# Convolution stack, gated attention and a bit-pattern expert lookup, sixteen batches

A Trainium2 kernel in raw Bass, and a series of changes to it. Each change is traced through the code, then its result is given.

After a prologue of nine dilated convolution blocks, a projection to `H` and layer-norm statistics, the kernel software-pipelines 16 batches. In step s, batch s+1 is projected (stage P), batch s attends (A), batch s-1 finishes attention and forms its bits (F), batch s-2 runs table lookups (X), and batch s-3 is unpacked and stored (Y). The tensor, scalar and vector engines walk the same `PLAN` of six groups with two halves. The two PSUM banks of `work` serve as a ring whose fills count in `work_full` and whose releases count in `work_act` or `work_dve`; the class `Ring` computes these counts. The steps in which all stages are on are partly rolled into a hardware loop of two steps per turn, and hand-written semaphore counts order all engines.

## The inputs

The reference program's inputs, by name, type and shape:

~~~text
x: float32 [16, 4, 375]
L0_tok_conv_w: float32 [9, 4, 4, 3]
L0_tok_conv_b: float32 [9, 4]
L0_tok_bn_gamma: float32 [9, 4]
L0_tok_bn_beta: float32 [9, 4]
L0_tok_bn_mean: float32 [9, 4]
L0_tok_bn_var: float32 [9, 4]
L0_tok_out_w: float32 [64, 4, 1]
L0_tok_out_b: float32 [64]
L0_attn_ln_gamma: float32 [64]
L0_attn_ln_beta: float32 [64]
L0_attn_W_qkv: float32 [768, 64]
L0_attn_W_gate: float32 [256, 64]
L0_attn_b_gate: float32 [256]
L0_attn_W_final: float32 [64, 256]
L0_attn_b_final: float32 [64]
L0_ffn_weight: float32 [1, 8, 64, 64]
L0_ffn_proj_w: float32 [8, 64]
L0_ffn_proj_b: float32 [8]
L0_ffn_scale: float32 [1, 1, 64]
~~~

## The kernel

This version passes the check below.

~~~python
from contextlib import ExitStack
import concourse.bass as bass
from concourse import mybir
F32 = mybir.dt.float32
F16 = mybir.dt.float16
ALU = mybir.AluOpType
ACT = mybir.ActivationFunctionType
AX = mybir.AxisListType
B, CH, N = 16, 4, 375
BLOCKS, TAPS = 9, 3
C = 64
HEADS, D = 8, 32
INNER = HEADS * D
TP, TT = 125, 3
TPAD = TP + 1
HG = 2
E, PATTERNS = 8, 256
PAIRS = C // 2
LOOKS = PAIRS // 2
EPS = 1e-5
SCALE = float(D) ** -0.5
BASE = 256.0
ROUND = 1.5 * 2.0 ** 23
BC = B * CH
CUT = 188
GROUPS = HG * TT
NEG = -1
PLAN = [
    [["tokT", "R3", "look0"], ["q0", "k0", "sum"]],
    [["q1", "k1"], ["final", "look1", "look2"]],
    [["gate0", "look3"], ["gate1", "look4", "v01"]],
    [["v2", "look5", "R0", "look6"], ["sgnT", "look7", "look8"]],
    [["look9", "R1", "look10"], ["logit", "look11", "look12"]],
    [["one0", "look13", "R2"], ["one1", "look14", "look15"]],
]
STAGE = {"tokT": "P", "q0": "P", "q1": "P", "k0": "P", "k1": "P", "gate0": "P", "gate1": "P",
         "v01": "P", "v2": "P", "final": "F", "sgnT": "F", "logit": "F", "one0": "F", "one1": "F",
         "R0": "X", "R1": "X", "R2": "X", "R3": "Y", "sum": "Y"}
STAGE.update({f"look{i}": "X" for i in range(LOOKS)})
FREED_BY_ACT = {"gate0", "gate1", "sgnT", "one0", "one1", "v01", "v2"}
def uses_of(stages):
    return [n for g in PLAN for h in g for n in h if STAGE[n] in stages and n[0] != "R"]
class Ring:
    def __init__(self, stages, used, by_act, by_dve, even, before):
        self.names, self.used, self.by_act, self.by_dve, self.even = uses_of(stages), used, by_act, by_dve, even
        self.before = before
    def bank(self, name):
        return (self.names.index(name) + self.even) % 2
    def filled(self, name):
        return self.used + self.names.index(name) + 1
    def freed(self, name):
        i = self.names.index(name)
        act = name in FREED_BY_ACT
        n = sum((x in FREED_BY_ACT) == act for x in self.names[:i + 1])
        return (self.by_act if act else self.by_dve) + n
    def previous(self, name):
        i = self.names.index(name)
        if i >= 2:
            p = self.names[i - 2]
            return p in FREED_BY_ACT, self.freed(p)
        back = (self.before + self.names)[:2 + i] if len(self.before) == 2 else None
        if back is None:
            hist = self.before + self.names[:i]
            if len(hist) < 2:
                return None
            p = hist[-2]
        else:
            p = back[i]
        act = p in FREED_BY_ACT
        later = self.before[self.before.index(p) + 1:]
        n = sum((x in FREED_BY_ACT) == act for x in later)
        return act, (self.by_act if act else self.by_dve) - n
def build(nc, x, conv_w, conv_p, out_w, ln_g, ln_b, w_in, gate_b, w_fin, fin_b, experts, proj_w, proj_b,
          scale, c_ident, c_sel, c_sum, c_pat, c_score, c_bias, out):
    with ExitStack() as ctx:
        def sb(name, shape, dt=F32):
            return ctx.enter_context(nc.sbuf_tensor(name, shape, dt))
        def psum(name, shape, dt=F32):
            return ctx.enter_context(nc.psum_tensor(name, shape, dt))
        def sem(name):
            return ctx.enter_context(nc.semaphore(name))
        scores = psum("scores", [128, 2, 2, 512])
        attend = psum("attend", [128, 512])
        packed = psum("packed", [128, 512])
        work = psum("work", [128, 2, 512])
        cw = sb("cw", [BC, BLOCKS * TAPS, BC])
        cp = sb("cp", [128, 5, BLOCKS])
        bn_s = sb("bn_s", [BC, BLOCKS])
        bn_t = sb("bn_t", [BC, BLOCKS])
        ow = sb("ow", [BC + 1, B * C])
        lng = sb("lng", [TP, C])
        lnb = sb("lnb", [TP, C])
        finb = sb("finb", [TP, C])
        scl = sb("scl", [TP, C])
        w32 = sb("w32", [128, 4 * INNER])
        wh = sb("wh", [128, 4 * INNER], F16)
        wl = sb("wl", [128, 4 * INNER], F16)
        gb = sb("gb", [128, HG])
        gbh = sb("gbh", [128, HG])
        wf = sb("wf", [128, HG, C])
        wfh = sb("wfh", [128, HG, C])
        ex = sb("ex", [E, 2, PAIRS * C])
        pw32 = sb("pw32", [128, E])
        pwh = sb("pwh", [128, E], F16)
        pwl = sb("pwl", [128, E], F16)
        pb = sb("pb", [E, 1])
        ident = sb("ident", [128, 128], F16)
        sel = sb("sel", [128, LOOKS, PAIRS], F16)
        sums = sb("sums", [128, PAIRS])
        pat = sb("pat", [E, PATTERNS])
        score = sb("score", [E, PATTERNS], F16)
        sbias = sb("sbias", [128, 2])
        half = sb("half", [128, 48])
        xa = [sb(f"xa{i}", [BC + 1, N]) for i in range(2)]
        xt = sb("xt", [BC, N])
        hr = sb("hr", [BC, N])
        H = sb("H", [TP, B, TT, C])
        cen = sb("cen", [TP, B, TT, C])
        sq = sb("sq", [TP, B, TT, C])
        stat = sb("stat", [TP, 6, B, TT])
        sg = sb("sg", [128, 2, 2, PAIRS * C], F16)
        table = sb("table", [128, 2, PAIRS * C], F16)
        zn = sb("zn", [TP, 2, TT, C])
        tmp = sb("tmp", [TP, TT, C])
        zsp = [sb(f"zsp{i}", [TP, 2, TT, 2, C], F16) for i in range(2)]
        znT = sb("znT", [128, 2, N], F16)
        qk = sb("qk", [128, 4, HG, N], F16)
        stack = [sb(f"stack{i}", [128, 2, 4, HG, N], F16) for i in range(2)]
        vv = [sb(f"vv{i}", [TP, TT, INNER]) for i in range(2)]
        gate = [sb(f"gate{i}", [128, HG, N]) for i in range(2)]
        mx = sb("mx", [TP, 2, 4])
        probs = sb("probs", [TP, 2, 4, N])
        rs = sb("rs", [TP, 2, 4])
        ri = sb("ri", [TP, 2, 4])
        vn = sb("vn", [TP, 2, 4, D])
        att = sb("att", [128, HG, N])
        x3 = [sb(f"x3_{i}", [TP, TT, C]) for i in range(2)]
        c3 = sb("c3", [TP, TT, C])
        q3 = sb("q3", [TP, TT, C])
        z3 = sb("z3", [TP, TT, C])
        st3 = sb("st3", [TP, 4, TT])
        zsg = sb("zsg", [TP, 2, TT, 2, C], F16)
        zxT = [sb(f"zxT{i}", [128, 2, N], F16) for i in range(2)]
        bits = sb("bits", [E, N], F16)
        onehot = [sb(f"onehot{i}", [128, 2, N], F16) for i in range(2)]
        prod = sb("prod", [128, 8, N], F16)
        pk = sb("pk", [128, N])
        dig = sb("dig", [TP, TT, PAIRS])
        yy = sb("yy", [TP, TT, PAIRS, 2])
        yo = sb("yo", [TP, TT, C])
        ld_conv, ld_x, ld_ow, ld_ex, ld_w, ld_c = (sem(n) for n in ("ld_conv", "ld_x", "ld_ow", "ld_ex", "ld_w", "ld_c"))
        consts_set = sem("consts_set")
        ones_set = sem("ones_set")
        bn_ready = sem("bn_ready")
        conv_done = sem("conv_done")
        relu_lo, relu_hi = sem("relu_lo"), sem("relu_hi")
        shifted = sem("shifted")
        x_ready = sem("x_ready")
        h_done = sem("h_done")
        h_copied_v, h_copied_a = sem("h_copied_v"), sem("h_copied_a")
        tab_done, sg_ready = sem("tab_done"), sem("sg_ready")
        tab_ready = sem("tab_ready")
        w_pool, w_act, w_ready = sem("wp"), sem("wa"), sem("w_ready")
        ln_v, ln_a, ln_p = sem("ln_v"), sem("ln_a"), sem("ln_p")
        work_full, work_act, work_dve = sem("work_full"), sem("work_act"), sem("work_dve")
        zn_ready, pool_link, dve_link = sem("zn_ready"), sem("pool_link"), sem("dve_link")
        high_ready, stacked = sem("high_ready"), sem("stacked")
        scored, max_ready, exp_done = sem("scored"), sem("max_ready"), sem("exp_done")
        sum_inverse, v_ready, av_done, gated = sem("sum_inverse"), sem("v_ready"), sem("av_done"), sem("gated")
        cen_ready, sq_ready, var_ready, split_ready, sign_ready = (
            sem("cen_ready"), sem("sq_ready"), sem("var_ready"), sem("split_ready"), sem("sign_ready"))
        bits_ready = sem("bits_ready")
        cen_sum, norm_link, out_link = sem("cen_sum"), sem("norm_link"), sem("out_link")
        reduced, pk_copied, digits, y_ready, stored = (
            sem("reduced"), sem("pk_copied"), sem("digits"), sem("y_ready"), sem("stored"))
        block = ctx.enter_context(nc.Block())
        STEPS = B + 3
        LOOP0, LOOP1 = 4, 14
        def stages(s):
            on = {"P": 0 <= s + 1 < B, "F": 0 <= s - 1 < B, "X": 0 <= s - 2 < B, "Y": 0 <= s - 3 < B}
            return "".join(k for k in on if on[k])
        full = uses_of("PFXY")
        per_act = sum(n in FREED_BY_ACT for n in full)
        per_dve = len(full) - per_act
        def run_steps(eng, step):
            used = by_act = by_dve = 0
            before = []
            s = -1
            while s < STEPS:
                st = stages(s)
                names = uses_of(st)
                if s == LOOP0:
                    turns = (LOOP1 - LOOP0) // 2
                    with eng.Fori(0, turns) as j:
                        for k in range(2):
                            ring = Ring(st, j * (2 * len(full)) + (used + k * len(full)),
                                        j * (2 * per_act) + (by_act + k * per_act),
                                        j * (2 * per_dve) + (by_dve + k * per_dve),
                                        (used + k * len(full)) % 2, before[-2:] if k == 0 else names[-2:])
                            step(j * 2 + (s + k), (s + k) % 2, st + "A", ring)
                    used, by_act, by_dve = (used + 2 * turns * len(full), by_act + 2 * turns * per_act,
                                            by_dve + 2 * turns * per_dve)
                    s = LOOP1
                else:
                    step(s, s % 2, st + ("A" if 0 <= s < B else ""),
                         Ring(st, used, by_act, by_dve, used % 2, before[-2:]))
                    used += len(names)
                    by_act += sum(n in FREED_BY_ACT for n in names)
                    by_dve += sum(n not in FREED_BY_ACT for n in names)
                    s += 1
                before = before + names
        def transposed_tiles(bank):
            return work[:, bank, :].bitcast(F16)[:, 0:2 * TT * TPAD].rearrange("p (i n) -> p i n", n=TPAD)[:, :, 0:TP]
        def geq(eng, semaphore, count):
            if not isinstance(count, int) or count > 0:
                eng.wait_ge(semaphore, count)
        @block.sync
        def _(sp):
            sp.dma_start(xa[0][0:BC, :], x).then_inc(ld_x, 16)
            sp.dma_start(cw[:], conv_w).then_inc(ld_conv, 16)
            sp.dma_start(cp[:], conv_p).then_inc(ld_conv, 16)
            sp.dma_start(pat[:], c_pat).then_inc(ld_ex, 16)
            sp.dma_start(ex[:], experts).then_inc(ld_ex, 16)
            sp.dma_start(ow[:], out_w).then_inc(ld_ow, 16)
            for r in range(2):
                sp.dma_start(w32[C * r:C * r + C, :], w_in).then_inc(ld_w, 16)
                sp.dma_start(pw32[C * r:C * r + C, :], proj_w).then_inc(ld_w, 16)
            sp.dma_start(wf[:], w_fin).then_inc(ld_w, 16)
            sp.dma_start(gb[:], gate_b).then_inc(ld_w, 16)
            for dst, src in ((ident, c_ident), (sel, c_sel), (sums, c_sum), (score, c_score), (sbias, c_bias),
                             (pb, proj_b)):
                sp.dma_start(dst[:], src).then_inc(ld_c, 16)
            for dst, src in ((lng, ln_g), (lnb, ln_b), (finb, fin_b), (scl, scale)):
                sp.dma_start(dst[:], src.partition_broadcast(TP)).then_inc(ld_c, 16)
            def step(s, par, st, ring):
                if "Y" in st:
                    dst = out[s - 3:s - 2] if isinstance(s, int) else out[bass.ds(sp.snap(s - 3), 1)]
                    sp.wait_ge(y_ready, s - 3 + 1)
                    sp.dma_start(dst.rearrange("o (p t) c -> (o p) t c", t=TT), yo[:]).then_inc(stored, 16)
                if "P" in st:
                    b = s + 1
                    sp.wait_ge(work_dve, ring.freed("k1"))
                    geq(sp, stacked, 256 * b)
                    for r in range(4):
                        qi, ki = r // 2, 2 + r % 2
                        for h in range(4):
                            sp.dma_start(stack[1 - par][D * r:D * r + D, :, h, :, :],
                                         qk[D * h:D * h + D, qi:ki + 1:ki - qi, :, :]).then_inc(stacked, 16)
            run_steps(sp, step)
            sp.wait_ge(stored, 16 * B)
        @block.tensor
        def _(pe):
            def table_mm(i):
                bank = (attend, packed)[i % 2]
                if i == 0:
                    pe.wait_ge(ld_ex, 32)
                if i >= 2:
                    pe.wait_ge(sg_ready, i - 1)
                hp, dg, ch = i // 8, i // 4 % 2, i % 4
                pe.matmul(bank[:], pat[:, 128 * hp:128 * hp + 128], ex[:, dg, 512 * ch:512 * ch + 512],
                          start=True, stop=True).then_inc(tab_done, 1)
            pe.wait_ge(ld_conv, 32)
            pe.wait_ge(ld_x, 16)
            for n in range(BLOCKS):
                d = 2 ** n
                geq(pe, x_ready, n)
                cur = xa[n % 2]
                cuts = ((0, CUT), (CUT, N))
                spans = [[(k, max(lo, (2 - k) * d), hi) for k in (2, 1, 0) if max(lo, (2 - k) * d) < hi] for lo, hi in cuts]
                for t in range(TAPS):
                    for c in range(2):
                        if t >= len(spans[c]):
                            continue
                        k, lo, hi = spans[c][t]
                        sh = (2 - k) * d
                        mm = pe.matmul(scores[BC * c:BC * c + BC, n % 2, 0, lo - cuts[c][0]:hi - cuts[c][0]],
                                       cw[:, n * TAPS + k, :], cur[0:BC, lo - sh:hi - sh],
                                       start=(t == 0), stop=(t == len(spans[c]) - 1), skip_group_check=True)
                mm.then_inc(conv_done, 1)
                table_mm(n)
            pe.wait_ge(x_ready, BLOCKS)
            pe.wait_ge(ones_set, 2)
            pe.wait_ge(ld_ow, 16)
            for i in range(2 * TT):
                t, bh = i // 2, i % 2
                if i >= 4:
                    pe.wait_ge((h_copied_v, h_copied_a)[i % 2], (i - 4) // 2 + 1)
                pe.matmul(scores[0:TP, i % 4 // 2, i % 2, :], xa[BLOCKS % 2][:, t:N:TT], ow[:, 512 * bh:512 * bh + 512],
                          start=True, stop=True).then_inc(h_done, 1)
            for i in range(BLOCKS, 16):
                table_mm(i)
            pe.wait_ge(w_ready, 1)
            pe.wait_ge(ld_c, 160)
            pe.wait_ge(sg_ready, 16)
            pe.wait_ge(h_copied_v, TT)
            pe.wait_ge(h_copied_a, TT)
            def step(s, par, st, ring):
                nxt = 1 - par
                def open_bank(name):
                    prev = ring.previous(name)
                    if prev:
                        pe.wait_ge(work_act if prev[0] else work_dve, prev[1])
                    return work[:, ring.bank(name), :]
                def tokT():
                    pe.wait_ge(zn_ready, s + 2)
                    o = open_bank("tokT").bitcast(F16)
                    for i in range(2):
                        for t in range(TT):
                            mm = pe.transpose(o[:, TPAD * (TT * i + t):TPAD * (TT * i + t) + TP],
                                              zsp[nxt][:, i, t, :, :].rearrange("p a c -> p (a c)"), ident[0:TP, 0:TP])
                    mm.then_inc(work_full, 1)
                def feature_major(name, col, src):
                    if name == "q0":
                        pe.wait_ge(work_dve, ring.freed("tokT"))
                    o = open_bank(name)
                    pe.matmul(o[:, 0:N], wh[:, col:col + 128], znT[:, src, :], start=True, stop=False)
                    pe.matmul(o[:, 0:N], wl[:, col:col + 128], znT[:, src, :], start=False, stop=True).then_inc(work_full, 1)
                def token_major(name, tiles):
                    o = open_bank(name)
                    for j, t in enumerate(tiles):
                        for w in (wh, wl):
                            mm = pe.matmul(o[0:TP, INNER * j:INNER * j + INNER], znT[:, 1, TP * t:TP * t + TP],
                                           w[:, 2 * INNER:3 * INNER], start=(w is wh), stop=(w is wl))
                    mm.then_inc(work_full, 1)
                def final():
                    pe.wait_ge(gated, 2 * (s - 1) + 2)
                    o = open_bank("final")
                    for t in range(TT):
                        for g in range(HG):
                            mm = pe.matmul(o[0:TP, C * t:C * t + C], att[:, g, TP * t:TP * t + TP], wfh[:, g, :],
                                           start=(g == 0), stop=(g == HG - 1))
                    mm.then_inc(work_full, 1)
                def sgnT():
                    pe.wait_ge(split_ready, s)
                    pe.wait_ge(sign_ready, s)
                    o = open_bank("sgnT").bitcast(F16)
                    for i in range(2):
                        for t in range(TT):
                            mm = pe.transpose(o[:, TPAD * (TT * i + t):TPAD * (TT * i + t) + TP],
                                              zsg[:, i, t, :, :].rearrange("p a c -> p (a c)"), ident[0:TP, 0:TP])
                    mm.then_inc(work_full, 1)
                def logit():
                    pe.wait_ge(work_act, ring.freed("sgnT"))
                    o = open_bank("logit")
                    pe.matmul(o[0:E, 0:N], pwh[:], zxT[nxt][:, 0, :], start=True, stop=False)
                    pe.matmul(o[0:E, 0:N], pwl[:], zxT[nxt][:, 0, :], start=False, stop=True).then_inc(work_full, 1)
                def one(i):
                    if i == 0:
                        pe.wait_ge(work_dve, ring.freed("logit"))
                    o = open_bank(f"one{i}")
                    pe.matmul(o[:, 0:N], score[:, 128 * i:128 * i + 128], bits[:], start=True,
                              stop=True).then_inc(work_full, 1)
                def look(r):
                    o = open_bank(f"look{r}")
                    pe.matmul(o[:, 0:N], table[:, 0, 128 * r:128 * r + 128], onehot[par][:, 0, :], start=True, stop=False)
                    pe.matmul(o[:, 0:N], table[:, 1, 128 * r:128 * r + 128], onehot[par][:, 1, :], start=False,
                              stop=True).then_inc(work_full, 1)
                def reduce(q, b):
                    if q == 0:
                        geq(pe, pk_copied, b)
                    if q < 3:
                        pe.wait_ge(work_dve, ring.freed(f"look{4 * q + 3}"))
                    for c in range(4):
                        r = 4 * q + c
                        mm = pe.matmul(packed[32 * c:32 * c + 32, 0:N], sel[:, r, :], prod[:, r % 8, :],
                                       start=(q == 0), stop=(q == 3), skip_group_check=True)
                    mm.then_inc(reduced, 1)
                def total():
                    pe.wait_ge(pk_copied, s - 2)
                    o = open_bank("sum")
                    for t in range(TT):
                        mm = pe.matmul(o[0:TP, PAIRS * t:PAIRS * t + PAIRS], pk[:, TP * t:TP * t + TP], sums[:],
                                       start=True, stop=True)
                    mm.then_inc(work_full, 1)
                def last_reduce():
                    pe.wait_ge(work_dve, ring.by_dve)
                    reduce(3, s - 3)
                def sum_queries(b, g, slot):
                    pe.wait_ge(v_ready, 6 * b + g + 1)
                    if g % TT == 0:
                        geq(pe, gated, 2 * b + g // TT)
                    for h in range(4):
                        mm = pe.matmul(attend[32 * h:32 * h + 32, 0:N], vn[:, slot, h, :], probs[:, slot, h, :],
                                       start=(g % TT == 0), stop=(g % TT == TT - 1), skip_group_check=True)
                    mm.then_inc(av_done, 1)
                todo = {"tokT": tokT, "q0": lambda: feature_major("q0", 0, 1), "q1": lambda: feature_major("q1", 128, 1),
                        "k0": lambda: feature_major("k0", INNER, 1), "k1": lambda: feature_major("k1", INNER + 128, 1),
                        "gate0": lambda: feature_major("gate0", 3 * INNER, 0),
                        "gate1": lambda: feature_major("gate1", 3 * INNER + 128, 0),
                        "v01": lambda: token_major("v01", (0, 1)), "v2": lambda: token_major("v2", (2,)),
                        "final": final, "sgnT": sgnT, "logit": logit, "one0": lambda: one(0), "one1": lambda: one(1),
                        "R0": lambda: reduce(0, s - 2), "R1": lambda: reduce(1, s - 2), "R2": lambda: reduce(2, s - 2),
                        "R3": last_reduce, "sum": total}
                for r in range(LOOKS):
                    todo[f"look{r}"] = lambda r=r: look(r)
                if "A" in st:
                    pe.wait_ge(stacked, 256 * (s + 1))
                for g in range(GROUPS):
                    hg, t = g // TT, g % TT
                    for p in range(2):
                        if "A" in st:
                            geq(pe, exp_done, 24 * s + 4 * (g - 1) + 2 * p + 2)
                            for h in range(2):
                                mm = pe.matmul(scores[0:TP, p, h, 0:N], stack[par][:, 0, 2 * p + h, hg, TP * t:TP * t + TP],
                                               stack[par][:, 1, 2 * p + h, hg, :], start=True, stop=True)
                            mm.then_inc(scored, 1)
                        for name in PLAN[g][p]:
                            if STAGE[name] in st:
                                todo[name]()
                        if p == 1:
                            if g == 0 and "F" in st:
                                sum_queries(s - 1, 5, 1)
                            if g > 0 and "A" in st:
                                sum_queries(s, g - 1, (g - 1) % 2)
            run_steps(pe, step)
        @block.scalar
        def _(act):
            def table_sign(i):
                act.wait_ge(tab_done, i + 1)
                hp, dg, ch = i // 8, i // 4 % 2, i % 4
                act.activation(sg[:, hp, dg, 512 * ch:512 * ch + 512], (attend, packed)[i % 2][:],
                               ACT.Sign).then_inc(sg_ready, 1)
            act.wait_ge(ld_conv, 32)
            for n in range(BLOCKS):
                act.wait_ge(conv_done, n + 1)
                act.activation(hr[:, CUT:N], scores[BC:2 * BC, n % 2, 0, 0:N - CUT], ACT.Relu,
                               bias=cp[BC:2 * BC, 0, n:n + 1]).then_inc(relu_hi, 1)
                table_sign(n)
            for i in range(1, 2 * TT, 2):
                t, bh = i // 2, i % 2
                act.wait_ge(h_done, i + 1)
                act.activation(H[:, 8 * bh:8 * bh + 8, t, :], scores[0:TP, i % 4 // 2, 1, :].rearrange("p (b c) -> p b c", c=C),
                               ACT.Copy).then_inc(h_copied_a, 1)
            act.wait_ge(ld_w, 96)
            act.activation(wh[:], w32[:], ACT.Copy).then_inc(w_act, 1)
            for i in range(BLOCKS, 16):
                table_sign(i)
            act.wait_ge(ln_v, 2)
            act.activation(sq[:].rearrange("p b t c -> p (b t c)"), cen[:].rearrange("p b t c -> p (b t c)"),
                           ACT.Square).then_inc(ln_a, 1)
            def step(s, par, st, ring):
                nxt = 1 - par
                def high(i):
                    name = ("q0", "q1", "k0", "k1")[i]
                    if name == "q0":
                        geq(act, stacked, 256 * (s + 1))
                    act.wait_ge(work_full, ring.filled(name))
                    act.activation(qk[:, 2 * (i // 2), i % 2, :], work[:, ring.bank(name), 0:N], ACT.Copy,
                                   scale=(-SCALE if i < 2 else 1.0)).then_inc(high_ready, 1)
                def gates(i):
                    name = f"gate{i}"
                    if i == 0:
                        geq(act, gated, 2 * s)
                    act.wait_ge(work_full, ring.filled(name))
                    act.activation(gate[nxt][:, i, :], work[:, ring.bank(name), 0:N], ACT.Tanh, bias=gbh[:, i:i + 1],
                                   scale=0.5).then_inc(work_act, 1)
                def values(name, t, n):
                    if name == "v01":
                        geq(act, v_ready, 6 * s)
                    act.wait_ge(work_full, ring.filled(name))
                    act.activation(vv[nxt][:, t:t + n, :].rearrange("p t c -> p (t c)"),
                                   work[0:TP, ring.bank(name), 0:INNER * n], ACT.Copy).then_inc(work_act, 1)
                def sign():
                    act.wait_ge(cen_ready, s)
                    for r in range(2):
                        a = act.activation(zsg[:, 1, :, r, :], c3[:], ACT.Sign)
                    a.then_inc(sign_ready, 1)
                def transposed():
                    act.wait_ge(work_full, ring.filled("sgnT"))
                    act.activation(zxT[nxt][:].rearrange("p a (t n) -> p (a t) n", t=TT),
                                   transposed_tiles(ring.bank("sgnT")), ACT.Copy).then_inc(work_act, 1)
                def one(i):
                    name = f"one{i}"
                    act.wait_ge(work_full, ring.filled(name))
                    act.activation(onehot[nxt][:, i, :], work[:, ring.bank(name), 0:N], ACT.Relu,
                                   bias=sbias[:, i:i + 1]).then_inc(work_act, 1)
                def copy_packed():
                    act.wait_ge(reduced, 4 * (s - 3) + 4)
                    act.activation(pk[:], packed[:, 0:N], ACT.Copy).then_inc(pk_copied, 1)
                todo = {"q0": lambda: high(0), "q1": lambda: high(1), "k0": lambda: high(2), "k1": lambda: high(3),
                        "gate0": lambda: gates(0), "gate1": lambda: gates(1), "v01": lambda: values("v01", 0, 2),
                        "v2": lambda: values("v2", 2, 1), "sgnT": transposed, "one0": lambda: one(0),
                        "one1": lambda: one(1), "R3": copy_packed}
                for g in range(GROUPS):
                    for p in range(2):
                        if "A" in st:
                            act.wait_ge(max_ready, 12 * s + 2 * g + p + 1)
                            if p == 0:
                                geq(act, av_done, 6 * s + g - 1)
                            for h in range(2):
                                i = 2 * p + h
                                act.activation(probs[:, g % 2, i, :], scores[0:TP, p, h, 0:N], ACT.Exp, scale=-1.0,
                                               bias=mx[:, g % 2, i:i + 1],
                                               accum_out=rs[:, g % 2, i:i + 1]).then_inc(exp_done, 1)
                        for name in PLAN[g][p]:
                            if STAGE[name] in st and name in todo:
                                todo[name]()
                        if g == 2 and p == 0 and "F" in st:
                            sign()
            run_steps(act, step)
        @block.vector
        def _(dve):
            link = [0]
            def then(ins):
                link[0] += 1
                ins.then_inc(dve_link, 1)
                dve.wait_ge(dve_link, link[0])
            for i in range(2):
                dve.memset(xa[i][BC:BC + 1, :], 1.0).then_inc(ones_set, 1)
            dve.wait_ge(ld_conv, 32)
            for n in range(BLOCKS):
                cur, new = xa[n % 2], xa[(n + 1) % 2]
                dve.wait_ge(conv_done, n + 1)
                dve.tensor_scalar(hr[:, 0:CUT], scores[0:BC, n % 2, 0, 0:CUT], cp[0:BC, 0, n:n + 1], 0.0,
                                  ALU.add, ALU.max).then_inc(relu_lo, 1)
                dve.wait_ge(relu_lo, n + 1)
                dve.wait_ge(relu_hi, n + 1)
                dve.wait_ge(shifted, n + 1)
                dve.scalar_tensor_tensor(new[0:BC, :], hr[:], bn_s[:, n:n + 1], xt[:], ALU.mult, ALU.add).then_inc(x_ready, 1)
            for i in range(0, 2 * TT, 2):
                t, bh = i // 2, i % 2
                dve.wait_ge(h_done, i + 1)
                dve.tensor_copy(H[:, 8 * bh:8 * bh + 8, t, :],
                                scores[0:TP, i % 4 // 2, 0, :].rearrange("p (b c) -> p b c", c=C)).then_inc(h_copied_v, 1)
            dve.wait_ge(h_copied_v, TT)
            dve.wait_ge(h_copied_a, TT)
            s1, v1, m1 = stat[:, 0], stat[:, 1], stat[:, 4]
            dve.tensor_reduce(s1, H[:], AX.X, ALU.add).then_inc(ln_v, 1)
            dve.wait_ge(ln_v, 1)
            dve.scalar_tensor_tensor(cen[:].rearrange("p b t c -> p (b t) c"),
                                     s1.rearrange("p b t -> p (b t)").unsqueeze(2).to_broadcast([TP, B * TT, C]), -1.0 / C,
                                     H[:].rearrange("p b t c -> p (b t) c"), ALU.mult, ALU.add).then_inc(ln_v, 1)
            dve.wait_ge(w_act, 1)
            dve.tensor_tensor(wl[:], w32[:], wh[:], ALU.subtract)
            then(dve.tensor_copy(pwh[:], pw32[:]))
            dve.tensor_tensor(pwl[:], pw32[:], pwh[:], ALU.subtract)
            dve.tensor_scalar(gbh[:], gb[:], 0.5, None, ALU.mult)
            dve.tensor_scalar(wfh[:], wf[:], 0.5, None, ALU.mult).then_inc(w_ready, 1)
            dve.wait_ge(ln_a, 1)
            dve.tensor_reduce(v1, sq[:], AX.X, ALU.add).then_inc(ln_v, 1)
            dve.wait_ge(sg_ready, 16)
            dve.scalar_tensor_tensor(table[:], sg[:, :, 1, :], BASE, sg[:, :, 0, :], ALU.mult, ALU.add).then_inc(tab_ready, 1)
            dve.wait_ge(ld_c, 160)
            def step(s, par, st, ring):
                nxt = 1 - par
                def tokT():
                    dve.wait_ge(work_full, ring.filled("tokT"))
                    dve.tensor_copy(znT[:].rearrange("p a (t n) -> p (a t) n", t=TT),
                                    transposed_tiles(ring.bank("tokT"))).then_inc(work_dve, 1)
                def low(i):
                    name = ("q0", "q1", "k0", "k1")[i]
                    dve.wait_ge(high_ready, 4 * (s + 1) + (1, 3, 2, 4)[i])
                    dve.scalar_tensor_tensor(qk[:, 2 * (i // 2) + 1, i % 2, :], work[:, ring.bank(name), 0:N],
                                             (-SCALE if i < 2 else 1.0), qk[:, 2 * (i // 2), i % 2, :], ALU.mult,
                                             ALU.subtract).then_inc(work_dve, 1)
                def final():
                    dve.wait_ge(work_full, ring.filled("final"))
                    if "Y" in st or "X" in st:
                        geq(dve, y_ready, s - 2)
                    hz = H[:, bass.ds(s - 1, 1)] if not isinstance(s, int) else H[:, s - 1:s]
                    xr = x3[nxt][:].rearrange("p t c -> p (t c)")
                    dve.tensor_tensor(xr, work[0:TP, ring.bank("final"), 0:TT * C],
                                      hz.rearrange("p o t c -> p (o t c)"), ALU.add).then_inc(work_dve, 1)
                    dve.wait_ge(work_dve, ring.freed("final"))
                    dve.tensor_reduce(st3[:, 0], x3[nxt][:], AX.X, ALU.add).then_inc(cen_sum, 1)
                    dve.wait_ge(cen_sum, s)
                    dve.scalar_tensor_tensor(c3[:], st3[:, 0].unsqueeze(2).to_broadcast([TP, TT, C]), -1.0 / C, x3[nxt][:],
                                             ALU.mult, ALU.add).then_inc(cen_ready, 1)
                def variance():
                    dve.wait_ge(sq_ready, s)
                    dve.tensor_reduce(st3[:, 1], q3[:], AX.X, ALU.add).then_inc(var_ready, 1)
                    dve.wait_ge(var_ready, 2 * (s - 1) + 1)
                    dve.tensor_scalar(st3[:, 2], st3[:, 1], 1.0 / C, EPS, ALU.mult, ALU.add).then_inc(var_ready, 1)
                def logit():
                    dve.wait_ge(work_full, ring.filled("logit"))
                    dve.tensor_scalar(bits[:], work[0:E, ring.bank("logit"), 0:N], pb[:], 0.0, ALU.add,
                                      ALU.is_gt).then_inc(work_dve, 1)
                def look(r):
                    name = f"look{r}"
                    dve.wait_ge(work_full, ring.filled(name))
                    if r % 4 == 0:
                        geq(dve, reduced, 4 * (s - 2) + r // 4 - 1)
                    dve.tensor_tensor(prod[:, r % 8, :], work[:, ring.bank(name), 0:N], zxT[par][:, 1, :],
                                      ALU.mult).then_inc(work_dve, 1)
                def unpack():
                    dve.wait_ge(work_full, ring.filled("sum"))
                    geq(dve, y_ready, s - 3)
                    o = work[0:TP, ring.bank("sum"), 0:TT * PAIRS].rearrange("p (t c) -> p t c", t=TT)
                    dve.tensor_scalar(dig[:], o, 1.0 / BASE, ROUND, ALU.mult, ALU.add).then_inc(digits, 1)
                    dve.wait_ge(digits, 2 * (s - 3) + 1)
                    dve.tensor_scalar(yy[:, :, :, 1], dig[:], -ROUND, None, ALU.add).then_inc(digits, 1)
                    dve.wait_ge(digits, 2 * (s - 3) + 2)
                    dve.scalar_tensor_tensor(yy[:, :, :, 0], yy[:, :, :, 1], -BASE, o, ALU.mult, ALU.add).then_inc(work_dve, 1)
                todo = {"tokT": tokT, "q0": lambda: low(0), "q1": lambda: low(1), "k0": lambda: low(2),
                        "k1": lambda: low(3), "final": final, "logit": logit, "sum": unpack}
                for r in range(LOOKS):
                    todo[f"look{r}"] = lambda r=r: look(r)
                def inverse(b, slot, g):
                    dve.wait_ge(exp_done, 24 * b + 4 * g + 4)
                    dve.reciprocal(ri[:, slot, :], rs[:, slot, :]).then_inc(sum_inverse, 1)
                def apply_gate(b, hg, which):
                    dve.wait_ge(av_done, 6 * b + TT * hg + TT)
                    dve.scalar_tensor_tensor(att[:, hg, :], gate[which][:, hg, :], 1.0, attend[:, 0:N], ALU.add,
                                             ALU.mult).then_inc(gated, 1)
                for g in range(GROUPS):
                    for p in range(2):
                        if "A" in st:
                            dve.wait_ge(scored, 12 * s + 2 * g + p + 1)
                            dve.tensor_reduce(mx[:, g % 2, 2 * p:2 * p + 2], scores[0:TP, p, :, 0:N], AX.X,
                                              ALU.min).then_inc(max_ready, 1)
                        if p == 0:
                            if g == 0 and "F" in st:
                                inverse(s - 1, 1, 5)
                            if g > 0 and "A" in st:
                                inverse(s, (g - 1) % 2, g - 1)
                        for name in PLAN[g][p]:
                            if STAGE[name] in st and name in todo:
                                todo[name]()
                        if g == 0 and p == 1 and "F" in st:
                            apply_gate(s - 1, 1, nxt)
                        if g == 3 and p == 1 and "A" in st:
                            apply_gate(s, 0, par)
                        if g == 2 and p == 0 and "F" in st:
                            variance()
            run_steps(dve, step)
        @block.gpsimd
        def _(pool):
            link = [0]
            pool.memset(half[:], -0.5).then_inc(consts_set, 1)
            pool.wait_ge(consts_set, 1)
            pool.wait_ge(ld_conv, 32)
            pool.tensor_scalar(bn_s[:], cp[0:BC, 4, :], EPS, None, ALU.add).then_inc(bn_ready, 1)
            pool.wait_ge(bn_ready, 1)
            pool.tensor_tensor(bn_t[:], bn_s[:], half[0:BC, 0:BLOCKS], ALU.pow).then_inc(bn_ready, 1)
            pool.wait_ge(bn_ready, 2)
            pool.tensor_tensor(bn_s[:], bn_t[:], cp[0:BC, 1, :], ALU.mult).then_inc(bn_ready, 1)
            pool.wait_ge(bn_ready, 3)
            pool.tensor_tensor(bn_t[:], bn_s[:], cp[0:BC, 3, :], ALU.mult).then_inc(bn_ready, 1)
            pool.wait_ge(bn_ready, 4)
            pool.tensor_tensor(bn_t[:], cp[0:BC, 2, :], bn_t[:], ALU.subtract).then_inc(bn_ready, 1)
            pool.wait_ge(bn_ready, 5)
            pool.wait_ge(ld_x, 16)
            for n in range(BLOCKS):
                geq(pool, x_ready, n)
                pool.tensor_scalar(xt[:], xa[n % 2][0:BC, :], bn_t[:, n:n + 1], None, ALU.add).then_inc(shifted, 1)
            s1, v1, r1, r2, t1, t2 = (stat[:, i] for i in range(6))
            hv = half[0:TP, :].rearrange("p (b t) -> p b t", t=TT)
            def chain(ins):
                link[0] += 1
                ins.then_inc(ln_p, 1)
                pool.wait_ge(ln_p, link[0])
            pool.wait_ge(ln_v, 3)
            chain(pool.tensor_scalar(t1, v1, 1.0 / C, EPS, ALU.mult, ALU.add))
            chain(pool.tensor_tensor(r1, t1, hv, ALU.pow))
            chain(pool.tensor_tensor(t2, r1, r1, ALU.mult))
            chain(pool.tensor_tensor(t1, t2, v1, ALU.mult))
            chain(pool.tensor_scalar(t2, t1, 1.0 / C, EPS, ALU.mult, ALU.add))
            chain(pool.tensor_tensor(r2, t2, hv, ALU.pow))
            pool.wait_ge(ld_c, 160)
            def normalise(b, par):
                def one_b(a):
                    return a[:, bass.ds(b, 1)] if not isinstance(b, int) else a[:, b:b + 1]
                def wide(v):
                    return v.rearrange("p o t -> p (o t)").unsqueeze(2).to_broadcast([TP, TT, C])
                def rows(v):
                    return v[:].unsqueeze(1).to_broadcast([TP, TT, C])
                zt, nt = zn[:, 0], zn[:, 1]
                high = [zsp[par][:, i, :, 0, :] for i in range(2)]
                low = [zsp[par][:, i, :, 1, :] for i in range(2)]
                hb = one_b(H).rearrange("p o t c -> p (o t) c")
                k = 9 * b
                geq(pool, pool_link, k)
                geq(pool, zn_ready, b)
                def nxt(ins, i):
                    ins.then_inc(pool_link, 1)
                    pool.wait_ge(pool_link, k + i)
                cb, r1b = one_b(cen).rearrange("p o t c -> p (o t) c"), wide(one_b(stat[:, 2]))
                pool.tensor_tensor(high[0], cb, r1b, ALU.mult).then_inc(pool_link, 1)
                nxt(pool.tensor_tensor(zt, cb, r1b, ALU.mult), 2)
                nxt(pool.tensor_tensor(tmp[:], zt, wide(one_b(stat[:, 3])), ALU.mult), 3)
                nxt(pool.tensor_tensor(nt, tmp[:], rows(lng), ALU.mult), 4)
                pool.tensor_tensor(high[1], nt, rows(lnb), ALU.add).then_inc(pool_link, 1)
                pool.tensor_tensor(tmp[:], zt, rows(finb), ALU.add).then_inc(pool_link, 1)
                nxt(pool.tensor_tensor(nt, nt, rows(lnb), ALU.add), 7)
                pool.tensor_tensor(hb, hb, tmp[:], ALU.add).then_inc(pool_link, 1)
                pool.tensor_tensor(low[0], zt, high[0], ALU.subtract).then_inc(pool_link, 1)
                pool.tensor_tensor(low[1], nt, high[1], ALU.subtract).then_inc(zn_ready, 1)
            normalise(0, 0)
            def step(s, par, st, ring):
                nxt = 1 - par
                def scale_values(b, g, slot, which):
                    pool.wait_ge(sum_inverse, 6 * b + g + 1)
                    geq(pool, av_done, 6 * b + g - 1)
                    hg, t = g // TT, g % TT
                    pool.tensor_tensor(vn[:, slot], vv[which][:, t, 128 * hg:128 * hg + 128].rearrange("p (h d) -> p h d", d=D),
                                       ri[:, slot, :].unsqueeze(2).to_broadcast([TP, 4, D]), ALU.mult).then_inc(v_ready, 1)
                def square():
                    pool.wait_ge(cen_ready, s)
                    pool.tensor_tensor(q3[:], c3[:], c3[:], ALU.mult).then_inc(sq_ready, 1)
                def norm3():
                    k = 3 * (s - 1)
                    pool.wait_ge(var_ready, 2 * s)
                    geq(pool, split_ready, s - 1)
                    pool.tensor_tensor(st3[:, 3], st3[:, 2], half[0:TP, 0:TT], ALU.pow).then_inc(norm_link, 1)
                    pool.wait_ge(norm_link, k + 1)
                    wide = st3[:, 3].unsqueeze(2).to_broadcast([TP, TT, C])
                    pool.tensor_tensor(zsg[:, 0, :, 0, :], c3[:], wide, ALU.mult).then_inc(norm_link, 1)
                    pool.tensor_tensor(z3[:], c3[:], wide, ALU.mult).then_inc(norm_link, 1)
                    pool.wait_ge(norm_link, k + 3)
                    pool.tensor_tensor(zsg[:, 0, :, 1, :], z3[:], zsg[:, 0, :, 0, :], ALU.subtract).then_inc(split_ready, 1)
                def output():
                    pool.wait_ge(work_dve, ring.freed("sum"))
                    geq(pool, stored, 16 * (s - 3))
                    y3 = yy[:].rearrange("p t c g -> p t (c g)")
                    pool.tensor_tensor(yo[:], y3, scl[:].unsqueeze(1).to_broadcast([TP, TT, C]), ALU.mult).then_inc(out_link, 1)
                    pool.wait_ge(out_link, s - 2)
                    pool.tensor_tensor(yo[:], yo[:], x3[nxt][:], ALU.add).then_inc(y_ready, 1)
                if "F" in st:
                    scale_values(s - 1, 5, 1, nxt)
                if "Y" in st:
                    output()
                if "A" in st:
                    scale_values(s, 0, 0, par)
                if "F" in st:
                    square()
                if "A" in st:
                    scale_values(s, 1, 1, par)
                if "F" in st:
                    norm3()
                if "A" in st:
                    scale_values(s, 2, 0, par)
                if not isinstance(s, int) or s + 2 < B:
                    normalise(s + 2, par)
                if "A" in st:
                    for g in range(3, 5):
                        scale_values(s, g, g % 2, par)
            run_steps(pool, step)
_ORDER = ["x", "conv_w", "conv_p", "out_w", "ln_g", "ln_b", "w_in", "gate_b", "w_fin", "fin_b", "experts",
          "proj_w", "proj_b", "scale", "c_ident", "c_sel", "c_sum", "c_pat", "c_score", "c_bias"]
def kernel(**a):
    import numpy as np
    import concourse.bacc as bacc
    from concourse.bass_utils import run_bass_kernel_spmd
    f = {k: np.ascontiguousarray(v) for k, v in a.items()}
    z = lambda *s: np.zeros(s, np.float32)
    conv = z(BC, BLOCKS * TAPS, BC)
    ow = z(BC + 1, B * C)
    cwt = f["L0_tok_conv_w"].transpose(2, 0, 3, 1).reshape(CH, BLOCKS * TAPS, CH)
    for b in range(B):
        conv[CH * b:CH * b + CH, :, CH * b:CH * b + CH] = cwt
        ow[CH * b:CH * b + CH, C * b:C * b + C] = f["L0_tok_out_w"][:, :, 0].T
        ow[BC, C * b:C * b + C] = f["L0_tok_out_b"]
    par = np.stack([f["L0_tok_conv_b"], f["L0_tok_bn_gamma"], f["L0_tok_bn_beta"], f["L0_tok_bn_mean"],
                    f["L0_tok_bn_var"]])
    cp = np.ascontiguousarray(np.tile(par.transpose(2, 0, 1), (2 * B, 1, 1)))
    w_in = np.ascontiguousarray(np.concatenate([f["L0_attn_W_qkv"], f["L0_attn_W_gate"]]).T)
    experts = f["L0_ffn_weight"][0].transpose(0, 2, 1).reshape(E, PAIRS, 2, C).transpose(0, 2, 1, 3).reshape(E, 2, PAIRS * C)
    ident = np.eye(128, dtype=np.float16)
    sel = np.zeros((128, LOOKS, PAIRS), np.float16)
    for r in range(LOOKS):
        for j in range(2):
            sel[64 * j:64 * j + 64, r, 2 * r + j] = 1
    sums = np.tile(np.eye(PAIRS, dtype=np.float32), (4, 1))
    bit = ((np.arange(PATTERNS)[None, :] >> np.arange(E)[:, None]) & 1).astype(np.float32)
    score = (2 * (2 * bit - 1)).astype(np.float16)
    bias = (-(2 * bit - 1).sum(0) - (E - 1)).reshape(2, 128).T
    given = {
        "x": f["x"].reshape(BC, N), "conv_w": conv, "conv_p": cp, "out_w": ow, "ln_g": f["L0_attn_ln_gamma"],
        "ln_b": f["L0_attn_ln_beta"], "w_in": w_in, "gate_b": f["L0_attn_b_gate"].reshape(HG, 128).T,
        "w_fin": f["L0_attn_W_final"].T.reshape(HG, 128, C).transpose(1, 0, 2), "fin_b": f["L0_attn_b_final"],
        "experts": experts, "proj_w": f["L0_ffn_proj_w"].T, "proj_b": f["L0_ffn_proj_b"].reshape(E, 1),
        "scale": f["L0_ffn_scale"].reshape(C), "c_ident": ident, "c_sel": sel, "c_sum": sums, "c_pat": bit,
        "c_score": score, "c_bias": bias.astype(np.float32),
    }
    nc = bacc.Bacc("TRN2", target_bir_lowering=False, num_devices=1)
    arrays, args = {}, []
    for name in _ORDER:
        v = np.ascontiguousarray(given[name])
        arrays[f"in_{name}"] = v
        args.append(nc.dram_tensor(f"in_{name}", v.shape, mybir.dt.from_np(v.dtype), kind="ExternalInput").ap())
    args.append(nc.dram_tensor("out_0", (B, N, C), F32, kind="ExternalOutput").ap())
    build(nc, *args)
    r = run_bass_kernel_spmd(nc, [arrays], core_ids=[0])
    return r.results[0]["out_0"]
~~~

## The check

Each version is built for the chip and then run in the instruction-level simulator with its race detector on. The run must end, and the outputs must be finite and agree with the reference within bounds. A version can fail by a data race (a PSUM bank conflict among them), a semaphore race, a deadlock, NaN or inf, wrong values, a read of memory that it has not written, or a refusal by the build. The simulator fills memory that was never written with NaN and refuses most reads of bytes that still belong to an earlier tile.

## Change 1, to the kernel above

~~~diff
--- before.py
+++ after.py
@@ -142,7 +142,7 @@
         zsg = sb("zsg", [TP, 2, TT, 2, C], F16)
         zxT = [sb(f"zxT{i}", [128, 2, N], F16) for i in range(2)]
         bits = sb("bits", [E, N], F16)
-        onehot = [sb(f"onehot{i}", [128, 2, N], F16) for i in range(2)]
+        onehot = sb("onehot", [128, 2, N], F16)
         prod = sb("prod", [128, 8, N], F16)
         pk = sb("pk", [128, N])
         dig = sb("dig", [TP, TT, PAIRS])
@@ -175,7 +175,7 @@
             sem("reduced"), sem("pk_copied"), sem("digits"), sem("y_ready"), sem("stored"))
         block = ctx.enter_context(nc.Block())
         STEPS = B + 3
-        LOOP0, LOOP1 = 4, 14
+        LOOP0, LOOP1 = 3, 13
         def stages(s):
             on = {"P": 0 <= s + 1 < B, "F": 0 <= s - 1 < B, "X": 0 <= s - 2 < B, "Y": 0 <= s - 3 < B}
             return "".join(k for k in on if on[k])
@@ -352,8 +352,8 @@
                               stop=True).then_inc(work_full, 1)
                 def look(r):
                     o = open_bank(f"look{r}")
-                    pe.matmul(o[:, 0:N], table[:, 0, 128 * r:128 * r + 128], onehot[par][:, 0, :], start=True, stop=False)
-                    pe.matmul(o[:, 0:N], table[:, 1, 128 * r:128 * r + 128], onehot[par][:, 1, :], start=False,
+                    pe.matmul(o[:, 0:N], table[:, 0, 128 * r:128 * r + 128], onehot[:, 0, :], start=True, stop=False)
+                    pe.matmul(o[:, 0:N], table[:, 1, 128 * r:128 * r + 128], onehot[:, 1, :], start=False,
                               stop=True).then_inc(work_full, 1)
                 def reduce(q, b):
                     if q == 0:
@@ -472,7 +472,7 @@
                 def one(i):
                     name = f"one{i}"
                     act.wait_ge(work_full, ring.filled(name))
-                    act.activation(onehot[nxt][:, i, :], work[:, ring.bank(name), 0:N], ACT.Relu,
+                    act.activation(onehot[:, i, :], work[:, ring.bank(name), 0:N], ACT.Relu,
                                    bias=sbias[:, i:i + 1]).then_inc(work_act, 1)
                 def copy_packed():
                     act.wait_ge(reduced, 4 * (s - 3) + 4)
@@ -587,9 +587,9 @@
                     geq(dve, y_ready, s - 3)
                     o = work[0:TP, ring.bank("sum"), 0:TT * PAIRS].rearrange("p (t c) -> p t c", t=TT)
                     dve.tensor_scalar(dig[:], o, 1.0 / BASE, ROUND, ALU.mult, ALU.add).then_inc(digits, 1)
-                    dve.wait_ge(digits, 2 * (s - 3) + 1)
+                    dve.wait_ge(digits, 3 * (s - 3) + 1)
                     dve.tensor_scalar(yy[:, :, :, 1], dig[:], -ROUND, None, ALU.add).then_inc(digits, 1)
-                    dve.wait_ge(digits, 2 * (s - 3) + 2)
+                    dve.wait_ge(digits, 3 * (s - 3) + 2)
                     dve.scalar_tensor_tensor(yy[:, :, :, 0], yy[:, :, :, 1], -BASE, o, ALU.mult, ALU.add).then_inc(work_dve, 1)
                 todo = {"tokT": tokT, "q0": lambda: low(0), "q1": lambda: low(1), "k0": lambda: low(2),
                         "k1": lambda: low(3), "final": final, "logit": logit, "sum": unpack}
~~~

The change replaces the two `onehot` buffers with one, starts the rolled loop one step earlier, and multiplies `s - 3` by 3 instead of 2 in the two `digits` waits of `unpack`. Two things are to be checked: whether every `look` matmul of a batch has read `onehot` before `one` writes the next batch there, and whether each `digits` wait equals the increments issued by then.

`PLAN[5]` holds `["one0", "look13", "R2"]`, with `one` in stage F and `look` in stage X. In step 2 the tensor queue issues `one0` for batch 1 and then `look13` for batch 0, which reads `onehot[:, 0, :]`. ACT guards its Relu with `act.wait_ge(work_full, ring.filled(name))`; `one0` is the 26th name of that step and `look13` the 27th, so the wait is met once the `one0` matmul completes. ACT's `max_ready` wait in that half goes back to a `scored` increment issued before `one0`. The Relu therefore writes batch 1 into `onehot[:, 0, :]` with nothing ordering it after `look13`, which still needs batch 0.

`unpack` increments `digits` twice per batch. In step 3 the waits ask 1 and 2, and hold. In step 4 the first asks 3 * 1 + 1 = 4 after 2 + 1 = 3 increments, so DVE would wait on its own later instruction. That second fault is met later: in step 2 the bank of `one1` already waits for the Relu of `one0`, and step 4's `sum` follows on the same tensor queue. The unordered write to `onehot` comes first.

Verdict: it fails with a data race.

Result: the version failed with a data race.

~~~text
RaceCondition: Single-core race (core 0)
WRITE(onehot) without proper synchronization with prior op READ(onehot) which is PE instruction #368, but this WRITE is only synchronized with PE instructions through #367.
Prior Instruction I-807 :  PE Matmult wait:S[work_dve]>=37 out=[dt.float32@work_set:[[1024, 128], [1, 375]]] in=[dt.float16@onehot_set:[[750, 128], [1, 375]], dt.float16@table_set+1664:[[4096, 128], [1, 128]]] start_tensor_calc=True stop_tensor_calc=False tile_size=(128, 128) tile_position=(0, 0) 
Current Instruction I-2519 : ACT Activation wait:S[work_full]>=58 out=[dt.float16@onehot_set:[[750, 128], [1, 375]]] in=[dt.float32@work_set+512:[[1024, 128], [1, 375]], dt.float32@sbias_set:[[2, 128], [1, 1]], 1, 0] func=ActivationFunctionType.Relu  update:S[work_act]++1
~~~

## Change 2, to the kernel above

~~~diff
--- before.py
+++ after.py
@@ -175,7 +175,7 @@
             sem("reduced"), sem("pk_copied"), sem("digits"), sem("y_ready"), sem("stored"))
         block = ctx.enter_context(nc.Block())
         STEPS = B + 3
-        LOOP0, LOOP1 = 4, 14
+        LOOP0, LOOP1 = 3, 13
         def stages(s):
             on = {"P": 0 <= s + 1 < B, "F": 0 <= s - 1 < B, "X": 0 <= s - 2 < B, "Y": 0 <= s - 3 < B}
             return "".join(k for k in on if on[k])
@@ -728,12 +728,12 @@
                 if "F" in st:
                     norm3()
                 if "A" in st:
-                    scale_values(s, 2, 0, par)
+                    for g in range(2, 4):
+                        scale_values(s, g, g % 2, par)
                 if not isinstance(s, int) or s + 2 < B:
                     normalise(s + 2, par)
                 if "A" in st:
-                    for g in range(3, 5):
-                        scale_values(s, g, g % 2, par)
+                    scale_values(s, 4, 0, par)
             run_steps(pool, step)
 _ORDER = ["x", "conv_w", "conv_p", "out_w", "ln_g", "ln_b", "w_in", "gate_b", "w_fin", "fin_b", "experts",
           "proj_w", "proj_b", "scale", "c_ident", "c_sel", "c_sum", "c_pat", "c_score", "c_bias"]
~~~

The change starts the rolled loop at step 3 instead of 4, ending it at 13, and moves the Pool engine's `scale_values` for group 3 ahead of `normalise(s + 2, par)`. Two things are to be checked: whether `sum_inverse` and `av_done` reach group 3's counts without that step's `normalise`, and whether step 3 has the stages and `Ring` counts that the loop body assumes.

DVE issues group 3's reciprocal at group 4, p 0, after `exp_done` 24s+16, and it raises `sum_inverse` to the 6s+4 that `scale_values(s, 3, ...)` asks. On the way `apply_gate(s, 0, par)` needs `av_done` 6s+3, hence `v_ready` 6s+3 from group 2's scaling. Pool's own `av_done` wait is 6s+2, from `sum_queries` of group 1. Scaling of groups 0 to 2, `square` and `norm3` all precede group 3 on Pool. `normalise(s + 2, par)` raises `zn_ready` to s+3, while `tokT` of step s asks s+2, given in step s-1. Neither count depends on the delayed call.

Step 3 has batches 4, 2, 1 and 0 in P, F, X and Y; step 12 has 13, 11, 10 and 9, so every looped step is full. Steps -1 to 2 use 9, 9, 14 and 30 ring slots: `used` enters at 62, `by_act` at 22, `by_dve` at 40. A full step adds 31, 7 and 24, so a turn adds 62 and bank parity repeats. Step 2 and each full step end in `look14`, `look15`, so `before` holds on every turn.

Verdict: it passes the check.

Result: the version passed the check.

## Change 3, on top of change 2

~~~diff
--- before.py
+++ after.py
@@ -175,7 +175,7 @@
             sem("reduced"), sem("pk_copied"), sem("digits"), sem("y_ready"), sem("stored"))
         block = ctx.enter_context(nc.Block())
         STEPS = B + 3
-        LOOP0, LOOP1 = 3, 13
+        LOOP0, LOOP1 = 4, 14
         def stages(s):
             on = {"P": 0 <= s + 1 < B, "F": 0 <= s - 1 < B, "X": 0 <= s - 2 < B, "Y": 0 <= s - 3 < B}
             return "".join(k for k in on if on[k])
~~~

The change moves the rolled loop's bounds from steps 3 to 13 to steps 4 to 14, so step 3 is unrolled and step 13 is rolled. Two things are to be checked: whether the `Ring` counts, bank parity and `before` names entering at step 4 hold on every turn, and whether step 13 inside the loop keeps `normalise(s + 2, par)` within the batches.

Steps -1 to 3 use 9, 9, 14, 30 and 31 ring slots, so the loop enters with `used` 93, `by_act` 29 and `by_dve` 64. A full step has 31 names, 7 freed by ACT and 24 by DVE, and `j * (2 * len(full))` adds 62 a turn; `even` is thus 1 for k 0 and 0 for k 1 on every turn. Step 3 and each full step end in `look14`, `look15`, so `previous` yields `by_dve - 1` for `tokT` and `by_dve` for `look0` on the first turn and on later ones. Five turns leave 403, 99 and 304 for step 14.

Step 13 has batches 14, 12, 11 and 10 in P, F, X and Y, all below 16, so the full list of names fits. Inside the loop `normalise(s + 2, par)` runs unconditionally, for batches 6 to 15, and `H` has 16. At batch 15 its entry count 9 * 15 = 135 equals fifteen calls of nine `pool_link` increments. Unrolled step 14 fails `s + 2 < B`. Unrolled step 3 normalises batch 5 and skips waits of zero, such as `geq(pool, stored, 16 * (s - 3))`, where no earlier store exists.

Verdict: it passes the check.

Result: the version passed the check.

## Change 4, to the kernel above

~~~diff
--- before.py
+++ after.py
@@ -142,7 +142,7 @@
         zsg = sb("zsg", [TP, 2, TT, 2, C], F16)
         zxT = [sb(f"zxT{i}", [128, 2, N], F16) for i in range(2)]
         bits = sb("bits", [E, N], F16)
-        onehot = [sb(f"onehot{i}", [128, 2, N], F16) for i in range(2)]
+        onehot = sb("onehot", [128, 2, N], F16)
         prod = sb("prod", [128, 8, N], F16)
         pk = sb("pk", [128, N])
         dig = sb("dig", [TP, TT, PAIRS])
@@ -175,7 +175,7 @@
             sem("reduced"), sem("pk_copied"), sem("digits"), sem("y_ready"), sem("stored"))
         block = ctx.enter_context(nc.Block())
         STEPS = B + 3
-        LOOP0, LOOP1 = 4, 14
+        LOOP0, LOOP1 = 3, 13
         def stages(s):
             on = {"P": 0 <= s + 1 < B, "F": 0 <= s - 1 < B, "X": 0 <= s - 2 < B, "Y": 0 <= s - 3 < B}
             return "".join(k for k in on if on[k])
@@ -352,8 +352,8 @@
                               stop=True).then_inc(work_full, 1)
                 def look(r):
                     o = open_bank(f"look{r}")
-                    pe.matmul(o[:, 0:N], table[:, 0, 128 * r:128 * r + 128], onehot[par][:, 0, :], start=True, stop=False)
-                    pe.matmul(o[:, 0:N], table[:, 1, 128 * r:128 * r + 128], onehot[par][:, 1, :], start=False,
+                    pe.matmul(o[:, 0:N], table[:, 0, 128 * r:128 * r + 128], onehot[:, 0, :], start=True, stop=False)
+                    pe.matmul(o[:, 0:N], table[:, 1, 128 * r:128 * r + 128], onehot[:, 1, :], start=False,
                               stop=True).then_inc(work_full, 1)
                 def reduce(q, b):
                     if q == 0:
@@ -472,7 +472,7 @@
                 def one(i):
                     name = f"one{i}"
                     act.wait_ge(work_full, ring.filled(name))
-                    act.activation(onehot[nxt][:, i, :], work[:, ring.bank(name), 0:N], ACT.Relu,
+                    act.activation(onehot[:, i, :], work[:, ring.bank(name), 0:N], ACT.Relu,
                                    bias=sbias[:, i:i + 1]).then_inc(work_act, 1)
                 def copy_packed():
                     act.wait_ge(reduced, 4 * (s - 3) + 4)
@@ -587,9 +587,9 @@
                     geq(dve, y_ready, s - 3)
                     o = work[0:TP, ring.bank("sum"), 0:TT * PAIRS].rearrange("p (t c) -> p t c", t=TT)
                     dve.tensor_scalar(dig[:], o, 1.0 / BASE, ROUND, ALU.mult, ALU.add).then_inc(digits, 1)
-                    dve.wait_ge(digits, 2 * (s - 3) + 1)
+                    dve.wait_ge(digits, 3 * (s - 3) + 1)
                     dve.tensor_scalar(yy[:, :, :, 1], dig[:], -ROUND, None, ALU.add).then_inc(digits, 1)
-                    dve.wait_ge(digits, 2 * (s - 3) + 2)
+                    dve.wait_ge(digits, 3 * (s - 3) + 2)
                     dve.scalar_tensor_tensor(yy[:, :, :, 0], yy[:, :, :, 1], -BASE, o, ALU.mult, ALU.add).then_inc(work_dve, 1)
                 todo = {"tokT": tokT, "q0": lambda: low(0), "q1": lambda: low(1), "k0": lambda: low(2),
                         "k1": lambda: low(3), "final": final, "logit": logit, "sum": unpack}
@@ -668,9 +668,7 @@
                 high = [zsp[par][:, i, :, 0, :] for i in range(2)]
                 low = [zsp[par][:, i, :, 1, :] for i in range(2)]
                 hb = one_b(H).rearrange("p o t c -> p (o t) c")
-                k = 9 * b
-                geq(pool, pool_link, k)
-                geq(pool, zn_ready, b)
+                k = 8 * b
                 def nxt(ins, i):
                     ins.then_inc(pool_link, 1)
                     pool.wait_ge(pool_link, k + i)
@@ -683,7 +681,7 @@
                 pool.tensor_tensor(tmp[:], zt, rows(finb), ALU.add).then_inc(pool_link, 1)
                 nxt(pool.tensor_tensor(nt, nt, rows(lnb), ALU.add), 7)
                 pool.tensor_tensor(hb, hb, tmp[:], ALU.add).then_inc(pool_link, 1)
-                pool.tensor_tensor(low[0], zt, high[0], ALU.subtract).then_inc(pool_link, 1)
+                pool.tensor_tensor(low[0], zt, high[0], ALU.subtract)
                 pool.tensor_tensor(low[1], nt, high[1], ALU.subtract).then_inc(zn_ready, 1)
             normalise(0, 0)
             def step(s, par, st, ring):
@@ -700,7 +698,6 @@
                 def norm3():
                     k = 3 * (s - 1)
                     pool.wait_ge(var_ready, 2 * s)
-                    geq(pool, split_ready, s - 1)
                     pool.tensor_tensor(st3[:, 3], st3[:, 2], half[0:TP, 0:TT], ALU.pow).then_inc(norm_link, 1)
                     pool.wait_ge(norm_link, k + 1)
                     wide = st3[:, 3].unsqueeze(2).to_broadcast([TP, TT, C])
~~~

The change shares one `onehot`, shifts the loop, rescales the `digits` waits, counts eight `pool_link` increments per `normalise`, and drops entry waits in `normalise` and `norm3`. Two things are to be checked: whether the `digits` waits in `unpack` ask only for increments already issued, and whether all `look` matmuls of a batch finish reading `onehot` before `one` overwrites it.

Each `unpack` issues two `digits` increments, so step 4's first wait asks 4 when only 3 exist; DVE would stop there. In step 2 the Relu of `one0` for batch 1 waits for no tensor instruction after its own matmul, while `look13` of batch 0 comes next on the tensor queue and reads the same `onehot`. Both places are faulty, at steps 4 and 2.

Pool meets a third fault earlier. `normalise(0, 0)` ends in `pool.tensor_tensor(low[0], zt, high[0], ALU.subtract)`, now without an increment, and `low[1]`, whose `zn_ready` Pool no longer awaits. Step -1 has only stage P, so `normalise(1, 1)` follows with no wait between. Its second instruction writes `zt`, a view of `zn`, and Pool's last wait was `pool_link` 7, before both subtractions. The write is unordered against the `low[0]` read.

Step 0's `tokT` needs `zn_ready` 2, the end of this call, so steps 2 and 4 come later. The Trainium skill, "GPSIMD Engine Reference", says a core starts its next instruction once its share of the previous one is finished; the partitions match, so that page names no hazard here, but the race detector still demands a wait.

Verdict: it fails with a data race.

Result: the version failed with a data race.

~~~text
RaceCondition: Single-core race (core 0)
WRITE(zn) without proper synchronization with prior op READ(zn) which is Pool instruction #35, but this WRITE is only synchronized with Pool instructions through #33.
Prior Instruction I-4292 :  PL TensorTensor out=[dt.float16@zsp0_set+64:[[768, 125], [128, 3], [1, 64]]] in=[dt.float32@zn_set:[[384, 125], [1, 192]], dt.float16@zsp0_set:[[768, 125], [128, 3], [1, 64]]] op=AluOpType.subtract 
Current Instruction I-4295 :  PL TensorTensor out=[dt.float32@zn_set:[[384, 125], [1, 192]]] in=[dt.float32@cen_set+192:[[3072, 125], [1, 192]], dt.float32@stat_set+99:[[288, 125], [1, 3], [0, 64]]] op=AluOpType.mult  update:S[pool_link]++1
~~~
